# A change to a kernel

A Trainium2 kernel in raw Bass. Each change is traced through the code before it is run; then its result is given, and at the end why.

## The inputs

From the reference program:

~~~python
kernel_name = 'mk_cond_seq_d4_seqx_r2_d945b5'
~~~

The reference program's inputs, by name, type and shape:

~~~text
x: float32 [2, 2048, 512]
itok_B_0_15: int32 [2]
itok_B_34_63: int32 [2]
fside_Bx16xSxS_0: float32 [2, 16, 2048, 2048]
condB_theta: float32 [2]
condB_phi: float32 [2]
condB_safetyscore: float32 [2]
mask_Bx1xSxS_bk0: bool [2, 1, 2048, 2048]
L0_cond_down_W: float32 [128, 512]
L0_cond_down_b: float32 [128]
L0_cond_up_W: float32 [512, 128]
L0_cond_up_b: float32 [512]
L0_cond_expert_W: float32 [16, 128, 128]
L0_cond_expert_b: float32 [16, 128]
L0_cond_domain_emb: float32 [16, 128]
L0_cond_ln_gamma: float32 [512]
L0_cond_ln_beta: float32 [512]
L1_cond_W_ada: float32 [512, 1024]
L1_cond_b_ada: float32 [1024]
L1_cond_Wq: float32 [512, 512]
L1_cond_bq: float32 [512]
L1_cond_Wk: float32 [512, 512]
L1_cond_bk: float32 [512]
L1_cond_Wv: float32 [512, 512]
L1_cond_bv: float32 [512]
L1_cond_Wo: float32 [512, 512]
L1_cond_bo: float32 [512]
L1_cond_W1: float32 [512, 2048]
L1_cond_b1: float32 [2048]
L1_cond_W2: float32 [2048, 512]
L1_cond_b2: float32 [512]
L1_cond_g2: float32 [512]
L1_cond_beta2: float32 [512]
L3_cond_U: float32 [512, 32]
L3_cond_V: float32 [512, 32]
L3_cond_safety_bias: float32 [512]
L3_cond_gate_w1: float32 [128, 512]
L3_cond_gate_b1: float32 [128]
L3_cond_gate_w2: float32 [1, 128]
L3_cond_gate_b2: float32 [1]
L3_cond_resp_w: float32 [512, 32]
L3_cond_resp_b: float32 [512]
~~~

## The kernel

This version passes the check below. Parts that the changes do not touch are left out, as marked.

~~~python
import math
from contextlib import ExitStack
import numpy as np
import concourse.bass as bass
from concourse import mybir
F32 = mybir.dt.float32
F32R = mybir.dt.float32r
BF16 = mybir.dt.bfloat16
I32 = mybir.dt.int32
U8 = mybir.dt.uint8
ALU = mybir.AluOpType
ACT = mybir.ActivationFunctionType
AX = mybir.AxisListType
P = 128
D = 512
DC = D // P
HEADS = 16
HD = D // HEADS
# ... lines 19 to 23 left out
TOK = 512
TJ = TOK // P
# ... lines 26 to 37 left out
def after(eng, sem, n):
    if not isinstance(n, int) or n > 0:
        eng.wait_ge(sem, n)
def shape_constants():
# ... lines 42 to 45 left out
    out[:, C_IOTA:C_IOTA + EXPERTS] = np.arange(EXPERTS, dtype=np.float32)
    out[:, C_IDENT:C_IDENT + P] = np.eye(P, dtype=np.float32)
    out[:, C_STACK:C_STACK + 2 * HD] = np.tile(np.eye(2 * HD, dtype=np.float32), (2, 1))
# ... lines 49 to 66 stand in the diff
    def __call__(self, ins):
        self.n += 1
        ins.then_inc(self.sem, 1)
        self.eng.wait_ge(self.sem, self.base + self.n)
def setup_stage(nc, net, em):
    B = net.B
    with ExitStack() as ctx:
        def sb(name, shape, dt=F32):
            return ctx.enter_context(nc.sbuf_tensor(name, shape, dt))
        def sem(name):
            return ctx.enter_context(nc.semaphore(name))
# ... lines 78 to 130 left out
        def _(dve):
            v = nc.vector
            link = Chain(dve, s_dve, 0)
# ... lines 134 to 191 left out
            for n in range(2 * B):
                b, k = divmod(n, 2)
                dve.wait_ge(s_ada, n + 1)
                to = net.ada_scale[:, b, :] if k == 0 else net.ada_shift[:, b, :]
                ins = v.tensor_tensor(to, ps_ada[n % 2][:], b_ada[:, k * D:(k + 1) * D], ALU.add)
                ins.then_inc(s_ada_out, 1)
                if k == 0:
                    dve.wait_ge(s_ada_out, n + 1)
                    link(v.tensor_scalar(to, to, 1.0, None, ALU.add))
        @block.tensor
        def _(pe):
            pe.wait_ge(s_rep, 1)
            pe.wait_ge(s_big, 5 * 16)
            for n in range(2 * B):
                b, k = divmod(n, 2)
                after(pe, s_ada_out, n - 1)
# ... lines 208 to 211 left out
def embed_weights(nc, ctx):
    def sb(name, shape, dt=F32):
        return ctx.enter_context(nc.sbuf_tensor(name, shape, dt))
# ... lines 215 to 222 left out
    em.up_b = sb("em_up_b", [P, D])
    em.gamma = sb("em_gamma", [P, D])
    em.beta = sb("em_beta", [P, D])
    em.bv = sb("em_bv", [P, D])
    em.x_in = sb("em_x_in", [P, TJ, D])
    em.gs = [sb(f"em_gs{i}", [P, 2, DC, RANK + 1]) for i in range(2)]
    em.s_x = ctx.enter_context(nc.semaphore("em_x_in_done"))
    em.s_w = ctx.enter_context(nc.semaphore("em_weights_in"))
    em.n_w = 14
    return em
def load_embed_weights(sp, net, em):
    xv = net.given["x"].rearrange("b (t j p) d -> (b t) p j d", j=TJ, p=P)
    sp.dma_start(em.x_in[:], xv[0]).then_inc(em.s_x, 16)
# ... lines 236 to 238 left out
    for to, v in ((em.up_b, net.given["up_b"]), (em.gamma, net.given["ln_gamma"]), (em.beta, net.given["ln_beta"]), (em.bv, net.given["bv"])):
# ... lines 240 to 246 left out
def embed_stage(nc, net, em):
    B, S = net.B, net.S
    NB = S // TOK
    NT = B * NB
    MPR = B * S // P // NT
    STEPS = RANK // NT
    with ExitStack() as ctx:
        def sb(name, shape, dt=F32):
            return ctx.enter_context(nc.sbuf_tensor(name, shape, dt))
        def sem(name):
            return ctx.enter_context(nc.semaphore(name))
# ... lines 258 to 260 left out
        down_b, bqk, up_b, gamma, beta, bv = em.down_b, em.bqk, em.up_b, em.gamma, em.beta, em.bv
        x_in, gs, s_x, s_w, n_w = em.x_in, em.gs, em.s_x, em.s_w, em.n_w
        x_up = sb("em_x_up", [P, TJ, D])
# ... lines 264 to 271 stand in the diff
        qk_lo = sb("em_qk_lo", [P, 2, DC, TOK], F32R)
        v_out = sb("em_v_out", [P, HEADS, TJ, HD])
        mask_in = sb("em_mask_in", [P, MPR, S], U8)
        mask_out = sb("em_mask_out", [P, 2, S], BF16)
        stats = sb("em_stats", [P, TJ, 6])
        mv = sb("em_mv", [P, 2, TJ, 2])
        wait_cell = sb("em_wait_cell", [P, 1])
        rstd = sb("em_rstd", [P, 2, TJ])
# ... lines 280 to 297 left out
        ps_u = [ctx.enter_context(nc.psum_tensor(f"em_ps_u{i}", [P, 512], F32)) for i in range(2)]
        ps_d = ctx.enter_context(nc.psum_tensor("em_ps_d", [P, 512], F32))
        s_tr = sem("em_transposed")
# ... lines 301 to 306 left out
        s_res = sem("em_res_ready")
# ... lines 308 to 312 left out
        s_xup = sem("em_x_up_ready")
        s_mv = sem("em_moments")
        s_rs = sem("em_rstd_ready")
        s_cen = sem("em_centred")
# ... lines 317 to 330 stand in the diff
        s_mk = sem("em_masks_scaled")
        s_mk_st = [sem(f"em_masks_stored{i}") for i in range(2)]
        s_gsr = sem("em_gs_products_ready")
# ... lines 334 to 341 left out
        def batch_of(n):
            return n // NB
        def chunk_x(n, c):
            return c if n == 0 else 4 + 8 * (n - 1) + c
        def chunk_x1(n, c):
            return 8 + 8 * n + c if n < NT - 1 else 4 + 8 * n + c
        block = ctx.enter_context(nc.Block())
# ... lines 349 to 362 stand in the diff
                    after(sp, s_mk, MPR * p)
                    sp.dma_start(mask_in[:], mask_v[p]).then_inc(s_mk_in, 16)
# ... lines 365 to 372 left out
                            sp.wait_ge(s_mk, w + 1)
                            sp.dma_start(net.negm[w * P:(w + 1) * P, :], mask_out[:, i, :]).then_inc(s_mk_st[i], 16)
# ... lines 375 to 383 stand in the diff
            for i in range(2):
                sp.wait_ge(s_mk_st[i], 16 * NT * MPR // 2)
        @block.tensor
        def _(pe):
            ident = net.consts[:, C_IDENT:C_IDENT + P]
            pe.wait_ge(s_w, 16 * n_w)
            def to_columns(src, t, c):
                after(pe, s_tev, t - 1)
                for j in range(TJ):
                    last = pe.transpose(ps_t[t % 2][:, j * P:(j + 1) * P], src[:, j, c * P:(c + 1) * P], ident)
                last.then_inc(s_tr, 1)
            def x_columns(n, chunks):
                pe.wait_ge(s_x, 16 * (n + 1))
                for c in chunks:
                    to_columns(x_in, chunk_x(n, c), c)
# ... lines 399 to 405 stand in the diff
                    pe.wait_ge(s_adc, 1)
                elif g >= 3:
# ... lines 408 to 414 left out
                for k in range(DC):
                    if i == 0:
                        pe.wait_ge(s_tev, chunk_x1(p, k) + 1)
# ... lines 418 to 424 left out
            def down_project(n):
                after(pe, s_hid2, n)
                after(pe, s_gst, STEPS * n)
# ... lines 428 to 431 left out
            def expert(n):
                pe.wait_ge(s_gelu, n + 1)
                pe.matmul(ps_d[:], net.exp_w[:, batch_of(n), :], hid[:], start=True, stop=True).then_inc(s_exp, 1)
            def up_project(n, parts):
                pe.wait_ge(s_hid2, n + 1)
                for j in parts:
                    after(pe, s_res, 4 * n + j - 1)
                    pe.matmul(ps_u[j % 2][:], hid2[:, j * P:(j + 1) * P], up[:], start=True, stop=True).then_inc(s_up, 1)
            def gs_dots(n, k):
                i = STEPS * n + k
                if k == 0:
                    pe.wait_ge(s_hid2, n + 1)
                pe.wait_ge(s_gsr, i + 1)
                pe.matmul(ps_d[:, 0:2 * (RANK + 1)], ones[:], gs_part[:].rearrange("p m r -> p (m r)"),
                          start=True, stop=True).then_inc(s_dot, 1)
            def ada_columns():
                for i in range(4):
                    src = (net.ada_scale, net.ada_shift)[i % 2][:, i // 2, :]
# ... lines 450 to 453 left out
            def gs_end(k):
                if k == 0:
                    pe.wait_ge(s_gsr, RANK + 1)
                    pe.wait_ge(s_tev, chunk_x1(NT - 1, DC - 1) + 1)
# ... lines 458 to 476 left out
            for r in range(NT + 1):
                p, front, back = r - 1, r < NT, r >= 1
                if front:
                    down_project(r)
                if back:
                    project(p, 0)
                if front:
                    expert(r)
                if back:
                    project(p, 1)
                if front:
                    gs_dots(r, 0)
# ... lines 489 to 492 left out
                if back:
                    project(p, 2)
                if front:
                    up_project(r, (2, 3))
                if r == 0:
# ... lines 498 to 511 stand in the diff
                if not front:
                    gs_end(4)
                if back:
                    project(p, 7)
                if front:
                    gs_dots(r, 2)
                if back:
                    project(p, 8)
                if r + 1 < NT:
                    x_columns(r + 1, (0, 1))
                if back:
                    project(p, 9)
                if r + 1 < NT:
                    x_columns(r + 1, (2, 3))
                if front:
                    gs_dots(r, 3)
                if back:
                    project(p, 10)
                if front:
                    x1_columns(r, (0, 1))
                if back:
                    project(p, 11)
                if front:
                    x1_columns(r, (2, 3))
        @block.scalar
        def _(act):
            act.wait_ge(s_w, 16 * n_w)
            def take_x(n, chunks):
                for c in chunks:
                    t = chunk_x(n, c)
                    act.wait_ge(s_tr, t + 1)
                    act.activation(x_t[:, c, :], ps_t[t % 2][:], ACT.Copy).then_inc(s_tev, 1)
            def take_x1(n, chunks):
                b = batch_of(n)
                act.wait_ge(s_adc, 1)
                for c in chunks:
                    t = chunk_x1(n, c)
                    act.wait_ge(s_tr, t + 1)
# ... lines 550 to 552 left out
            def take_qk(p, i):
                k, c = divmod(i, 4)
                g = 12 * p + i
                act.wait_ge(s_qk, 8 * p + i + 1)
                after(act, s_split, 8 * p + i - 1)
                act.activation(qk32[:, i % 2, :], ps_q[g % 3][:], ACT.Identity,
# ... lines 559 to 564 stand in the diff
            def mask(p, j):
                w = MPR * p + j
                act.wait_ge(s_mk_in, 16 * (p + 1))
                after(act, s_mk_st[w % 2], 16 * (w // 2))
                act.activation(mask_out[:, w % 2, :], mask_in[:, j, :], ACT.Copy, scale=MASKED).then_inc(s_mk, 1)
            take_x(0, range(DC))
            for r in range(NT + 1):
                p, front, back = r - 1, r < NT, r >= 1
                if front:
                    act.wait_ge(s_down, r + 1)
                    act.activation(hid[:], ps_d[:], ACT.Gelu, bias=down_b[:, 0:1]).then_inc(s_gelu, 1)
                if back:
                    for i in range(4):
                        take_qk(p, i)
                    mask(p, 0)
                    take_qk(p, 4)
# ... lines 581 to 590 stand in the diff
                    take_x(r + 1, range(DC))
                if front:
                    take_x1(r, range(DC))
        @block.gpsimd
        def _(pool):
            step = Chain(pool, s_plink, 0)
            step(pool.memset(minus_half[:], -0.5))
            step(pool.memset(eps[:], LN_EPS))
            step(pool.memset(half_of[:], 0.5))
            step(pool.memset(gs_eps[:], GS_EPS))
            pool.wait_ge(s_w, 16 * n_w)
            def gs_norms(n, k):
                i = STEPS * n + k
                pool.wait_ge(s_n2, i + 1)
# ... lines 605 to 639 stand in the diff
            dve.wait_ge(s_w, 16 * n_w)
            unscale = 1.0 / math.sqrt(HD)
            def gs_products(src, step):
                step(v.tensor_tensor(gs_prod[:], src[:], src[:, :, :, 0:1].broadcast_to([P, 2, DC, RANK + 1]), ALU.mult))
                v.tensor_reduce(gs_part[:], gs_prod[:].rearrange("p m c r -> p m r c"), AX.X, ALU.add).then_inc(s_gsr, 1)
            dots = ps_d[:, 0:2 * (RANK + 1)].rearrange("p (m r) -> p m r", m=2)
            def gs_squares(n, k):
                dve.wait_ge(s_dot, STEPS * n + k + 1)
                v.tensor_copy(gs_norm[:, 0:2].unsqueeze(2), dots[:, :, 0:1]).then_inc(s_n2, 1)
            def gs_project(n, k):
                i = STEPS * n + k
                src, to = gs[i % 2], gs[(i + 1) % 2]
                step = Chain(dve, s_gs, i * 6 + 3)
                dve.wait_ge(s_nrm, i + 1)
                step(v.reciprocal(gs_norm[:, 2:4], gs_norm[:, 2:4]))
                over = gs_norm[:, 2:4].unsqueeze(2)
                v.tensor_tensor(gs_coef[:], dots[:, :, 1:RANK + 1], over.broadcast_to([P, 2, RANK]),
                                ALU.mult).then_inc(s_gst, 1)
                step(v.tensor_tensor(gs_col[:], src[:, :, :, 0], over.broadcast_to([P, 2, DC]), ALU.mult))
                dve.wait_ge(s_gst, i + 1)
                step(v.tensor_copy(gsq[:, :, :, i:i + 1], gs_col[:].unsqueeze(3)))
                step(v.tensor_tensor(gs_proj[:], gs_col[:].unsqueeze(3).broadcast_to([P, 2, DC, RANK]),
                                     gs_coef[:].unsqueeze(2).broadcast_to([P, 2, DC, RANK]), ALU.mult))
                step(v.tensor_tensor(to[:, :, :, 0:RANK], src[:, :, :, 1:RANK + 1], gs_proj[:], ALU.subtract))
                gs_products(to, step)
            def split(p, i):
                k, c = divmod(i, 4)
                slink = Chain(dve, s_split_link, 8 * p + i)
                dve.wait_ge(s_qk32, 8 * p + i + 1)
                if c == 0:
                    after(dve, s_qk_st[k], 32 * p)
                frm = qk32[:, i % 2, :]
                factor = unscale if k == 0 else 1.0
                slink(v.tensor_scalar(qk_hi[:, k, c, :], frm, factor, None, ALU.mult))
                v.scalar_tensor_tensor(qk_lo[:, k, c, :], frm, factor, qk_hi[:, k, c, :].bitcast(F32),
                                       ALU.mult, ALU.subtract).then_inc(s_split, 1)
# ... lines 676 to 689 stand in the diff
                v.memset(wait_cell[:], 0.0)
                for j in range(TJ):
                    last = v.bn_aggr(mv[:, half, j, :], stats[:, j, :])
                last.then_inc(s_mv, 1)
# ... lines 694 to 706 stand in the diff
                v.scalar_tensor_tensor(nmr[:], mv[:, 1, :, 0], -1.0, rstd[:, 1, :], ALU.mult, ALU.mult).then_inc(s_nmr, 1)
            def take_v(p, j):
                g = 12 * p + 8 + j
                dve.wait_ge(s_v, 4 * p + j + 1)
                if j == 0:
                    after(dve, s_v_st, 16 * p)
                v.tensor_tensor(v_out[:, :, j, :], ps_q[g % 3][:].rearrange("p (h d) -> p h d", d=HD),
                                bv[:].rearrange("p (h d) -> p h d", d=HD), ALU.add).then_inc(s_v_out, 1)
# ... lines 715 to 717 left out
            def take_end(k):
                dve.wait_ge(s_end, k + 1)
                v.tensor_copy(*ends[k]).then_inc(s_end_out, 1)
            v.memset(ones[:], 1.0)
            first = Chain(dve, s_gs, 0)
# ... lines 723 to 728 stand in the diff
                    dve.wait_ge(s_exp, r + 1)
                    after(dve, s_up, 4 * r)
                    v.tensor_scalar(hid2[:], ps_d[:], net.exp_bias[:, batch_of(r):batch_of(r) + 1], None,
                                    ALU.add).then_inc(s_hid2, 1)
                if back:
                    split(p, 0)
                if front:
                    gs_squares(r, 0)
# ... lines 737 to 740 left out
                if back:
                    split(p, 1)
                if front:
                    gs_project(r, 0)
# ... lines 745 to 748 left out
                if back:
                    split(p, 2)
# ... lines 751 to 753 left out
                if not front:
                    take_end(0)
                    take_end(1)
                if front:
                    centred(r, 0)
                    centred(r, 1)
# ... lines 760 to 804 stand in the diff
                    gs_project(r, 3)
                if back:
                    take_v(p, 3)
def attention_stage(nc, net):
    B, S = net.B, net.S
    QB = S // P
    RING = 8
    PCOLS = S - 256
    HALF = S // 2
    SPAN = RING * P
    QH = S // SPAN
# ... lines 816 to 818 left out
    KT = S // P
    CH = S // 512
# ... lines 821 to 827 left out
    with ExitStack() as ctx:
        def sb(name, shape, dt=F32):
            return ctx.enter_context(nc.sbuf_tensor(name, shape, dt))
        def sem(name):
            return ctx.enter_context(nc.semaphore(name))
        tiles = sb("at_tiles", [P, RING, S])
        k_st = [sb(f"at_k_stack{i}", [P, S], F32R) for i in range(2)]
        q_st = [sb(f"at_q_stack{i}", [P, SPAN], F32R) for i in range(2)]
        v_sb = [sb(f"at_v{i}", [P, KT, HD]) for i in range(2)]
        negm = sb("at_negmask", [P, RING, S], BF16)
# ... lines 838 to 843 left out
        ps_s = ctx.enter_context(nc.psum_tensor("at_ps_s", [P, S], F32))
# ... lines 845 to 868 left out
        def _(sp):
            bias_v = net.given["bias"].rearrange("b h (t p) k -> b h t p k", p=P)
            mask_v = net.negm.rearrange("(t p) k -> t p k", p=P)
            kv = [a.rearrange("(h d) (b s) -> h b d s", d=HD, s=S) for a in (net.k_hi, net.k_lo)]
# ... lines 873 to 882 left out
            def load_kq(n):
# ... lines 884 to 886 left out
                for part in range(4):
                    rows_of = slice(part * HD, (part + 1) * HD)
                    sp.dma_start(k_st[i][rows_of].bitcast(F32), kv[part // 2][h, b]).then_inc(s_kin[i], 16)
                    sp.dma_start(q_st[i][rows_of].bitcast(F32), qv[part % 2][h, b, qh]).then_inc(s_qin[i], 16)
# ... lines 891 to 918 left out
        def _(pool):
            for u in range(NU):
# ... lines 921 to 924 left out
                pool.tensor_tensor(tiles[:, s, 0:PCOLS], tiles[:, s, 0:PCOLS], negm[:, s, 0:PCOLS],
                                   ALU.add).then_inc(s_pool, 1)
# ... lines 927 to 1037 left out
        def _(dve):
# ... lines 1039 to 1057 left out
            def context(pr):
# ... lines 1059 to 1063 left out
                v.tensor_tensor(cx_all[:, s:s + 2, h * HD:(h + 1) * HD],
                                ps_c[:, P:P + 2 * HD].rearrange("p (j d) -> p j d", j=2),
                                rinv[:].unsqueeze(2).broadcast_to([P, 2, HD]), ALU.mult).then_inc(s_cxo, 1)
            def parts(pr):
# ... lines 1068 to 1073 left out
            for p in range(NP + 2):
# ... lines 1075 to 1085 left out
                if 1 <= p <= NP:
                    parts(p - 1)
                if u + 4 < NU:
                    scores(u + 4, 0)
def ffn_stage(nc, net):
    B, S = net.B, net.S
    NB = S // TOK
    NT = B * NB
    with ExitStack() as ctx:
        def sb(name, shape, dt=F32):
            return ctx.enter_context(nc.sbuf_tensor(name, shape, dt))
        def sem(name):
            return ctx.enter_context(nc.semaphore(name))
# ... lines 1099 to 1101 left out
        bo = sb("ff_bo", [P, D])
# ... lines 1103 to 1109 left out
        x1 = sb("ff_x1", [P, TJ, D])
        t2 = sb("ff_cols", [P, DC, TOK])
        res = sb("ff_res", [P, TJ, D])
# ... lines 1113 to 1119 left out
        stats = sb("ff_stats", [P, TJ, 6])
        mv = sb("ff_mv", [P, TJ, 2])
        wait_cell = sb("ff_wait_cell", [P, 1])
        rstd = sb("ff_rstd", [P, TJ])
# ... lines 1124 to 1128 left out
        s_cx = sem("ff_ctx_in")
        s_x1 = sem("ff_x1_in")
        s_ct = sem("ff_ctx_transposed")
# ... lines 1132 to 1137 stand in the diff
        s_n = sem("ff_norm_scaled")
        s_hn = sem("ff_norm_ready")
        s_x2 = sem("ff_x2_ready")
# ... lines 1141 to 1154 left out
        s_plink = sem("ff_pool_steps")
        s_x3_st = sem("ff_x3_stored")
        s_f_st = sem("ff_feats_stored")
        n_w = 6
# ... lines 1159 to 1170 stand in the diff
            sp.dma_start(x1[:], x1v[0]).then_inc(s_x1, 16)
            sp.dma_start(wo[:], net.given["Wo"].rearrange("(c p) n -> p c n", p=P)).then_inc(s_w, 16)
            sp.dma_start(b1[:], net.given["b1"]).then_inc(s_w, 16)
            for to, v in ((bo, net.given["bo"]), (b2, net.given["b2"]), (g2, net.given["g2"]), (beta2, net.given["beta2"])):
# ... lines 1175 to 1177 left out
            def emit(n, n0, b):
                if n0 >= 2:
                    sp.wait_ge(s_f_out, n - 1)
                    sp.dma_start(fv[n - 2], feats[:]).then_inc(s_f_st, 16)
                if n0 < NT - 1:
                    sp.wait_ge(s_ct, 4 * n + 4)
                    sp.dma_start(cx[:], cxv[n + 1]).then_inc(s_cx, 16)
                    sp.wait_ge(s_res, 4 * n + 4)
                    sp.dma_start(x1[:], x1v[n + 1]).then_inc(s_x1, 16)
                if n0 >= 1 and n0 <= NT:
                    sp.wait_ge(s_x3, 4 * n)
                    sp.dma_start(x3v[n - 1], x3[:]).then_inc(s_x3_st, 16)
            drive(sp, emit)
            sp.wait_ge(s_x3_st, 16 * NT)
            sp.wait_ge(s_f_st, 16 * NT)
        @block.tensor
        def _(pe):
            ident = net.consts[:, C_IDENT:C_IDENT + P]
            pe.wait_ge(s_w, 16 * n_w)
            def emit(n, n0, b):
                p, z = n - 1, n - 2
                front, middle, tail = n0 < NT, 1 <= n0 <= NT, n0 >= 2
                def to_columns(src, c, done):
                    for j in range(TJ):
                        last = pe.transpose(ps_t[c][:, j * P:(j + 1) * P], src[:, j, c * P:(c + 1) * P], ident)
                    last.then_inc(done, 1)
                def w1_groups(first):
                    for f in range(first, first + 8):
                        if f >= 12 or 4 <= f < 8:
                            pe.wait_ge(s_gelu, FC * p + f - 3)
                        elif f >= 8:
                            if front:
                                pe.wait_ge(s_res, 4 * n + f - 8 + 1)
# ... lines 1211 to 1222 left out
                if middle:
                    pe.wait_ge(s_hn, 4 * n)
                    for c in range(DC):
                        pe.wait_ge(s_ct_out, 4 * p + c + 1)
                        to_columns(hn, c, s_ht)
# ... lines 1228 to 1230 left out
                if tail:
                    pe.wait_ge(s_x3, 4 * z + 4)
                    for c in range(DC):
# ... lines 1234 to 1238 left out
                        to_columns(x3, c, s_xt)
# ... lines 1240 to 1248 left out
                if front:
                    pe.wait_ge(s_cx, 16 * (n + 1))
                    for c in range(DC):
# ... lines 1252 to 1255 left out
                        to_columns(cx, c, s_ct)
# ... lines 1257 to 1278 left out
            drive(pe, emit)
        @block.scalar
        def _(act):
            act.wait_ge(s_w, 16 * n_w)
            def emit(n, n0, b):
                p, z = n - 1, n - 2
                front, middle, tail = n0 < NT, 1 <= n0 <= NT, n0 >= 2
                def gelus(first):
                    for f in range(first, first + 8):
                        act.wait_ge(s_w1, FC * p + f + 1)
                        if n0 >= 2 and f == 0:
                            act.wait_ge(s_w2, 4 * (p - 1) + 4)
                        act.activation(hid[:, f, :], ps_m[f % 4][:], ACT.Gelu_apprx_sigmoid,
                                       bias=b1[:, f:f + 1]).then_inc(s_gelu, 1)
                if middle:
                    for c in range(DC):
                        act.wait_ge(s_ht, 4 * p + c + 1)
                        if n0 >= 2:
                            act.wait_ge(s_w1, FC * p)
                        act.activation(hn_t[:, c, :], ps_t[c][:], ACT.Copy).then_inc(s_ht_out, 1)
                    gelus(0)
                if tail:
                    for c in range(DC):
                        act.wait_ge(s_xt, 4 * z + c + 1)
                        act.wait_ge(s_wo, 4 * min(z + 2, NT) if n0 > NT else 4 * (z + 2))
                        act.activation(t2[:, c, :], ps_t[c][:], ACT.Copy).then_inc(s_xt_out, 1)
                    act.wait_ge(s_f, z + 1)
                    if n0 >= 3:
                        act.wait_ge(s_f_st, 16 * z)
                    act.activation(feats[:], ps_m[0][0:RANK, :], ACT.Copy).then_inc(s_f_out, 1)
                if front:
                    for c in range(DC):
                        act.wait_ge(s_ct, 4 * n + c + 1)
                        if tail:
                            act.wait_ge(s_f, z + 1)
                        elif middle:
                            act.wait_ge(s_wo, 4 * n)
                        act.activation(t2[:, c, :], ps_t[c][:], ACT.Copy).then_inc(s_ct_out, 1)
                if middle:
                    gelus(8)
            drive(act, emit)
        @block.gpsimd
        def _(pool):
            step = Chain(pool, s_plink, 0)
            step(pool.memset(minus_half[:], -0.5))
# ... lines 1324 to 1329 stand in the diff
                    if n0 >= 2:
                        pool.wait_ge(s_x3, 4 * (n - 1))
# ... lines 1332 to 1341 stand in the diff
                    for j in range(TJ):
                        pool.wait_ge(s_n, 4 * n + j + 1)
                        pool.tensor_tensor(hn[:, j, :], hn[:, j, :], beta2[:], ALU.add).then_inc(s_hn, 1)
                if middle:
                    for j in range(TJ):
                        pool.wait_ge(s_x3, 4 * (n - 1) + j + 1)
                        pool.tensor_tensor(net.sums[:, b, :], net.sums[:, b, :], x3[:, j, :], ALU.add).then_inc(s_acc, 1)
                        pool.wait_ge(s_acc, 4 * (n - 1) + j + 1)
            drive(pool, emit)
        @block.vector
        def _(dve):
            v = nc.vector
            dve.wait_ge(s_w, 16 * n_w)
            def emit(n, n0, b):
                p, z = n - 1, n - 2
# ... lines 1357 to 1366 stand in the diff
                        dve.wait_ge(s_res, 4 * n + j + 1)
                        last = v.bn_stats(stats[:, j, :], res[:, j, :])
                    link(last)
                    v.memset(wait_cell[:], 0.0)
                    for j in range(TJ):
                        last = v.bn_aggr(mv[:, j, :], stats[:, j, :])
                    last.then_inc(s_mv, 1)
                    dve.wait_ge(s_rs, n + 1)
                    if middle:
                        dve.wait_ge(s_ht, 4 * n)
                    for j in range(TJ):
                        link(v.tensor_scalar(hn[:, j, :], res[:, j, :], mv[:, j, 0:1], rstd[:, j:j + 1],
                                             ALU.subtract, ALU.mult))
                        v.tensor_tensor(hn[:, j, :], hn[:, j, :], g2[:], ALU.mult).then_inc(s_n, 1)
                if middle:
                    rot = Chain(dve, s_rot, p * 8)
                    dve.wait_ge(s_x2, p + 1)
                    if n0 >= 2:
                        dve.wait_ge(s_x3_st, 16 * p)
                        dve.wait_ge(s_acc, 4 * p)
                        dve.wait_ge(s_xt, 4 * p)
                    for j in range(TJ):
                        dve.wait_ge(s_w2, 4 * p + j + 1)
                        v.tensor_tensor(x2[:, j, :], ps_m[j][:], x2[:, j, :], ALU.add).then_inc(s_x2w, 1)
                        dve.wait_ge(s_x2w, 4 * p + j + 1)
                        x_sw = x2[:, j, :].rearrange("p (n f) -> p n f", f=2)[:, :, ::-1]
                        rot(v.tensor_tensor(swap[:].rearrange("p (n f) -> p n f", f=2), x_sw,
                                            net.rot_s[:, b, :].rearrange("p (n f) -> p n f", f=2), ALU.mult))
                        rot(v.tensor_tensor(x2[:, j, :], x2[:, j, :], net.rot_c[:, b, :], ALU.mult))
                        v.tensor_tensor(x3[:, j, :], x2[:, j, :], swap[:], ALU.add).then_inc(s_x3, 1)
                        dve.wait_ge(s_x3, 4 * p + j + 1)
            drive(dve, emit)
def output_stage(nc, net):
    B, S = net.B, net.S
    NB = S // TOK
    GH = D // 4
    BUFS = min(4, NB)
    TURNS = B * NB // BUFS
    C_Y = TJ
    with ExitStack() as ctx:
        def sb(name, shape, dt=F32):
            return ctx.enter_context(nc.sbuf_tensor(name, shape, dt))
        def sem(name):
            return ctx.enter_context(nc.semaphore(name))
# ... lines 1411 to 1477 left out
        def _(pe):
# ... lines 1479 to 1492 left out
            for b in range(B):
                with pe.Fori(b * NB // BUFS, (b + 1) * NB // BUFS) as m:
# ... lines 1495 to 1507 left out
        def _(dve):
            v = nc.vector
            link = Chain(dve, s_dve, 0)
# ... lines 1511 to 1515 left out
            link(v.tensor_tensor(resp[RANK:RANK + 1, :], resp[RANK:RANK + 1, :], extra[RANK:RANK + 1, :], ALU.add))
            dve.wait_ge(s_pool, 1)
            v.tensor_scalar(pooled[:].rearrange("p c b -> p (c b)"), ps_g[0][:, 0:DC * B], 1.0 / S, None,
                            ALU.mult).then_inc(s_pl, 1)
            dve.wait_ge(s_h1, 1)
            link(v.tensor_scalar(h1[:], ps_g[1][:, 0:B], gb1[:, 0:1], 0.0, ALU.add, ALU.max))
            v.tensor_scalar(h1[:], h1[:], gw2[:, 0:1], None, ALU.mult).then_inc(s_hr, 1)
            dve.wait_ge(s_sig, 2)
            link(v.tensor_tensor(strength[:], act_in[:], mod[:], ALU.mult))
            for b in range(B):
                last = v.tensor_scalar(resp_s[:, b, :], resp[:], strength[0:RANK + 1, b:b + 1], None, ALU.mult)
            last.then_inc(s_rs, 1)
            with dve.Fori(0, TURNS) as m:
                for i in range(BUFS):
                    dve.wait_ge(s_x3[i], 16 * m + 16)
                    for j in range(TJ):
                        dve.wait_ge(s_r, (BUFS * m + i) * TJ + j + 1)
                        v.tensor_tensor(x3[i][:, j, :], ps_r[j][:], x3[i][:, j, :], ALU.add).then_inc(s_y, 1)
def build_program(nc, t, out):
    B, S = t["x"].shape[0], t["x"].shape[1]
    def scratch(name, shape, dt=F32):
        return nc.dram_tensor(name, shape, dt, kind="Internal").ap()
    with ExitStack() as ctx:
        def sb(name, shape, dt=F32):
            return ctx.enter_context(nc.sbuf_tensor(name, shape, dt))
        net = Parts()
        net.B = B
# ... lines 1543 to 1549 stand in the diff
        net.x3 = scratch("x3", [B * S, D])
        net.feats = scratch("feats", [RANK, B * S])
        net.q_hi = scratch("q_hi", [D, B * S])
        net.q_lo = scratch("q_lo", [D, B * S])
        net.k_hi = scratch("k_hi", [D, B * S])
        net.k_lo = scratch("k_lo", [D, B * S])
        net.consts = sb("consts", [P, C_COLS])
        net.ident_bf = sb("ident_bf", [P, P], BF16)
        net.rot_c = sb("rot_c", [P, B, D])
        net.rot_s = sb("rot_s", [P, B, D])
        net.ada_scale = sb("ada_scale", [P, B, D])
        net.ada_shift = sb("ada_shift", [P, B, D])
        net.exp_w = sb("exp_w", [P, B, P])
        net.exp_bias = sb("exp_bias", [P, B])
        net.basis = sb("basis", [P, DC, RANK])
        net.sums = sb("sums", [P, B, D])
# ... lines 1566 to 1572 left out
def layout(inputs):
# ... lines 1574 to 1578 left out
    return {
# ... lines 1580 to 1583 left out
        "up_WT": flip(a["L0_cond_up_W"]), "up_b": a["L0_cond_up_b"],
# ... lines 1585 to 1589 left out
        "Wv": a["L1_cond_Wv"], "bv": a["L1_cond_bv"], "Wo": a["L1_cond_Wo"], "bo": a["L1_cond_bo"],
# ... lines 1591 to 1610 left out
~~~

## The check

Each version is built for the chip and then run in the instruction-level simulator with its race detector on. The run must end, and the outputs must be finite and agree with the reference within bounds. A version can fail by a data race, a semaphore race, a deadlock, NaN or inf, wrong values, a read of memory that it has not written, or a refusal by the build. The simulator fills memory that was never written with NaN and refuses most reads of bytes that still belong to an earlier tile.

## Change 1, to the kernel above

~~~diff
--- before.py
+++ after.py
@@ -49,18 +49,6 @@
     return out
 def rows(ap, n=P):
     return ap.rearrange("(a n) -> a n", a=1).broadcast_to([n, ap.shape[0]])
-def rounds(eng, last, batch_of, first_full, last_full, emit):
-    n = 0
-    while n <= last:
-        end = n
-        while first_full <= n and end + 1 <= last_full and batch_of(end + 1) == batch_of(n):
-            end += 1
-        if end > n:
-            with eng.Fori(n, end + 1) as i:
-                emit(i, n, batch_of(n))
-        else:
-            emit(n, n, batch_of(n))
-        n = end + 1
 class Chain:
     def __init__(self, eng, sem, base):
         self.eng, self.sem, self.base, self.n = eng, sem, base, 0
@@ -264,8 +252,7 @@
         x_t = sb("em_x_t", [P, DC, TOK])
         hid = sb("em_hid", [P, TOK])
         hid2 = sb("em_hid2", [P, TOK])
-        res = sb("em_res", [P, TJ, D])
-        x1 = sb("em_x1", [P, TJ, D])
+        rows_of = [sb(f"em_rows{i}", [P, TJ, D]) for i in range(2)]
         x1_t = [sb(f"em_x1_t{i}", [P, DC, TOK]) for i in range(2)]
         qk32 = sb("em_qk32", [P, 2, TOK])
         qk_hi = sb("em_qk_hi", [P, 2, DC, TOK], F32R)
@@ -317,14 +304,12 @@
         s_x0 = sem("em_affine_ready")
         s_nmr = sem("em_minus_mean_rstd_ready")
         s_u = sem("em_unit_rows_ready")
-        s_x1m = sem("em_x1_scaled")
-        s_x1 = sem("em_x1_ready")
         s_adt = sem("em_ada_transposed")
         s_adc = sem("em_ada_columns_ready")
         s_link = sem("em_dve_steps")
         s_plink = sem("em_pool_steps")
         s_split_link = sem("em_split_steps")
-        s_x1_st = sem("em_x1_stored")
+        s_u_st = [sem(f"em_unit_rows_stored{i}") for i in range(2)]
         s_qk_st = [sem(f"em_{a}_stored") for a in "qk"]
         s_v_st = sem("em_v_stored")
         s_mk_in = sem("em_masks_in")
@@ -349,14 +334,14 @@
         @block.sync
         def _(sp):
             xv = net.given["x"].rearrange("b (t j p) d -> (b t) p j d", j=TJ, p=P)
-            x1v = net.x1.rearrange("(t j p) d -> t p j d", j=TJ, p=P)
+            uv = net.unit.rearrange("(t j p) d -> t p j d", j=TJ, p=P)
             vv = net.v.rearrange("(t p) (h x) -> t p h x", p=P, h=HEADS)
             mask_v = net.given["mask"].rearrange("b o (t j p) k -> (b o t) p j k", j=MPR, p=P)
             negm_v = net.negm.rearrange("(t j p) k -> t p j k", j=2, p=P)
             for r in range(NT + 1):
                 p = r - 1
                 if r + 1 < NT:
-                    sp.wait_ge(s_xup, r + 1)
+                    sp.wait_ge(s_xup, 4 * r + 4)
                     sp.wait_ge(s_tr, chunk_x(r, DC - 1) + 1)
                     sp.dma_start(x_in[:], xv[r + 1]).then_inc(s_x, 16)
                 if r >= 1:
@@ -375,9 +360,10 @@
                     sp.wait_ge(s_v_out, 4 * p + 4)
                     sp.dma_start(vv[p], v_out[:].rearrange("p h j d -> p h (j d)")).then_inc(s_v_st, 16)
                 if r < NT:
-                    sp.wait_ge(s_x1, r + 1)
-                    sp.dma_start(x1v[r], x1[:]).then_inc(s_x1_st, 16)
-            sp.wait_ge(s_x1_st, 16 * NT)
+                    sp.wait_ge(s_u, 4 * r + 4)
+                    sp.dma_start(uv[r], rows_of[r % 2][:]).then_inc(s_u_st[r % 2], 16)
+            for i in range(2):
+                sp.wait_ge(s_u_st[i], 16 * NT // 2)
             sp.wait_ge(s_qk_st[0], 32 * NT)
             sp.wait_ge(s_qk_st[1], 32 * NT)
             sp.wait_ge(s_v_st, 16 * NT)
@@ -399,7 +385,7 @@
             def x1_columns(n, chunks):
                 pe.wait_ge(s_u, 4 * n + 4)
                 for c in chunks:
-                    to_columns(res, chunk_x1(n, c), c)
+                    to_columns(rows_of[n % 2], chunk_x1(n, c), c)
             def project(p, i):
                 g = 12 * p + i
                 if g == 0:
@@ -498,14 +484,15 @@
                     ada_columns()
                 if back:
                     project(p, 3)
+                if front:
+                    gs_dots(r, 1)
+                if back:
                     project(p, 4)
                 if not front:
                     gs_end(2)
                 if back:
                     project(p, 5)
-                if front:
-                    gs_dots(r, 1)
-                else:
+                if not front:
                     gs_end(3)
                 if back:
                     project(p, 6)
@@ -559,6 +546,7 @@
                                bias=bqk[:, k, c:c + 1]).then_inc(s_qk32, 1)
             def unit_rows(n):
                 act.wait_ge(s_nmr, n + 1)
+                res = rows_of[n % 2]
                 for j in range(TJ):
                     act.activation(res[:, j, :], res[:, j, :], ACT.Identity, bias=nmr[:, j:j + 1],
                                    scale=rstd[:, 1, j:j + 1]).then_inc(s_u, 1)
@@ -581,10 +569,11 @@
                     mask(p, 1)
                     take_qk(p, 5)
                     take_qk(p, 6)
+                if back:
+                    take_qk(p, 7)
                 if front:
                     unit_rows(r)
                 if back:
-                    take_qk(p, 7)
                     mask(p, 2)
                     mask(p, 3)
                 if r + 1 < NT:
@@ -605,35 +594,18 @@
                 glink = Chain(pool, s_gpool, i)
                 glink(pool.tensor_tensor(gs_norm[:, 2:4], gs_norm[:, 0:2], half_of[:], ALU.pow))
                 pool.tensor_tensor(gs_norm[:, 2:4], gs_norm[:, 2:4], gs_eps[:], ALU.add).then_inc(s_nrm, 1)
-            def add_up_bias(n):
-                pool.wait_ge(s_x, 16 * (n + 1))
-                if n >= 1:
-                    pool.wait_ge(s_res, 4 * n)
-                pool.tensor_tensor(x_up[:], x_in[:], up_b[:].unsqueeze(1).broadcast_to([P, TJ, D]),
-                                   ALU.add).then_inc(s_xup, 1)
             def root(n, half):
                 link = Chain(pool, s_plink, 4 + 2 * n + half)
                 pool.wait_ge(s_mv, 2 * n + half + 1)
                 link(pool.tensor_tensor(rstd[:, half, :], mv[:, half, :, 1], eps[:], ALU.add))
                 pool.tensor_tensor(rstd[:, half, :], rstd[:, half, :], minus_half[:], ALU.pow).then_inc(s_rs, 1)
-            add_up_bias(0)
             for r in range(NT):
-                b = batch_of(r)
                 gs_norms(r, 0)
                 root(r, 0)
                 root(r, 1)
                 gs_norms(r, 1)
-                if r + 1 < NT:
-                    add_up_bias(r + 1)
                 gs_norms(r, 2)
-                pool.wait_ge(s_u, 4 * r + 4)
-                after(pool, s_x1_st, 16 * r)
-                pool.tensor_tensor(x1[:], res[:], net.ada_scale[:, b, :].unsqueeze(1).broadcast_to([P, TJ, D]),
-                                   ALU.mult).then_inc(s_x1m, 1)
                 gs_norms(r, 3)
-                pool.wait_ge(s_x1m, r + 1)
-                pool.tensor_tensor(x1[:], x1[:], net.ada_shift[:, b, :].unsqueeze(1).broadcast_to([P, TJ, D]),
-                                   ALU.add).then_inc(s_x1, 1)
         @block.vector
         def _(dve):
             v = nc.vector
@@ -676,14 +648,18 @@
             def residual(n, j):
                 dve.wait_ge(s_up, 4 * n + j + 1)
                 if j == 0:
-                    dve.wait_ge(s_xup, n + 1)
-                    if n >= 1:
-                        dve.wait_ge(s_tr, chunk_x1(n - 1, DC - 1) + 1)
-                        dve.wait_ge(s_x1m, n)
-                v.tensor_tensor(res[:, j, :], ps_u[j % 2][:], x_up[:, j, :], ALU.add).then_inc(s_res, 1)
+                    dve.wait_ge(s_xup, 4 * n + 4)
+                    if n >= 2:
+                        dve.wait_ge(s_tr, chunk_x1(n - 2, DC - 1) + 1)
+                        dve.wait_ge(s_u_st[n % 2], 16 * (n // 2))
+                v.tensor_tensor(rows_of[n % 2][:, j, :], ps_u[j % 2][:], x_up[:, j, :], ALU.add).then_inc(s_res, 1)
+            def add_up_bias(n, parts):
+                for j in parts:
+                    dve.wait_ge(s_x, 16 * (n + 1))
+                    v.tensor_tensor(x_up[:, j, :], x_in[:, j, :], up_b[:], ALU.add).then_inc(s_xup, 1)
             def row_stats(n, half, j):
                 dve.wait_ge(s_res if half == 0 else s_x0, 4 * n + j + 1)
-                return v.bn_stats(stats[:, j, :], res[:, j, :])
+                return v.bn_stats(stats[:, j, :], rows_of[n % 2][:, j, :])
             def moments(n, half, last):
                 link = Chain(dve, s_link, 2 * n + half)
                 link(last)
@@ -694,13 +670,13 @@
             def centred(n, j):
                 if j == 0:
                     dve.wait_ge(s_mv, 2 * n + 1)
-                v.scalar_tensor_tensor(res[:, j, :], res[:, j, :], mv[:, 0, j, 0:1], gamma[:], ALU.subtract,
+                v.scalar_tensor_tensor(rows_of[n % 2][:, j, :], rows_of[n % 2][:, j, :], mv[:, 0, j, 0:1], gamma[:], ALU.subtract,
                                        ALU.mult).then_inc(s_cen, 1)
             def affine(n, j):
                 if j == 0:
                     dve.wait_ge(s_rs, 2 * n + 1)
                 dve.wait_ge(s_cen, 4 * n + j + 1)
-                v.scalar_tensor_tensor(res[:, j, :], res[:, j, :], rstd[:, 0, j:j + 1], beta[:], ALU.mult,
+                v.scalar_tensor_tensor(rows_of[n % 2][:, j, :], rows_of[n % 2][:, j, :], rstd[:, 0, j:j + 1], beta[:], ALU.mult,
                                        ALU.add).then_inc(s_x0, 1)
             def minus_mean(n):
                 dve.wait_ge(s_rs, 2 * n + 2)
@@ -723,6 +699,7 @@
             for m in range(2):
                 first(v.memset(gs[m][:, :, :, RANK:RANK + 1], 0.0))
             gs_products(gs[0], first)
+            add_up_bias(0, range(TJ))
             for r in range(NT + 1):
                 p, front, back = r - 1, r < NT, r >= 1
                 if front:
@@ -760,45 +737,47 @@
                 if back:
                     split(p, 3)
                 if front:
+                    gs_squares(r, 1)
                     centred(r, 2)
                     affine(r, 0)
                     centred(r, 3)
                     affine(r, 1)
                     row_stats(r, 1, 0)
                     affine(r, 2)
+                if back:
+                    split(p, 4)
+                if front:
+                    gs_project(r, 1)
                     row_stats(r, 1, 1)
                     affine(r, 3)
                     row_stats(r, 1, 2)
                     moments(r, 1, row_stats(r, 1, 3))
-                if back:
-                    split(p, 4)
-                if front:
-                    gs_squares(r, 1)
                 else:
                     take_end(2)
+                if back:
+                    split(p, 5)
                 if front:
                     minus_mean(r)
-                if back:
-                    split(p, 5)
-                if front:
-                    gs_project(r, 1)
                 else:
                     take_end(3)
                 if back:
                     split(p, 6)
+                if not front:
+                    take_end(4)
+                if back:
+                    split(p, 7)
                 if front:
                     gs_squares(r, 2)
-                else:
-                    take_end(4)
-                if back:
-                    split(p, 7)
+                if back:
+                    take_v(p, 0)
                 if front:
                     gs_project(r, 2)
                 if back:
-                    take_v(p, 0)
                     take_v(p, 1)
                 if front:
                     gs_squares(r, 3)
+                if r + 1 < NT:
+                    add_up_bias(r + 1, range(TJ))
                 if back:
                     take_v(p, 2)
                 if front:
@@ -1132,6 +1111,7 @@
         s_ct_out = sem("ff_ctx_t_ready")
         s_wo = sem("ff_wo_done")
         s_res = sem("ff_res_ready")
+        s_x1m = sem("ff_x1_scaled")
         s_x1b = sem("ff_x1_bias_ready")
         s_mv = sem("ff_moments")
         s_rs = sem("ff_rstd_ready")
@@ -1159,12 +1139,13 @@
         def batch_of(n):
             return min(max(n - 1, 0), NT - 1) // NB
         def drive(eng, emit):
-            rounds(eng, NT + 1, batch_of, 3, NT - 2, emit)
+            for n in range(NT + 2):
+                emit(n, n, batch_of(n))
         block = ctx.enter_context(nc.Block())
         @block.sync
         def _(sp):
             cxv = net.ctx.rearrange("(t j p) d -> t p j d", j=TJ, p=P)
-            x1v = net.x1.rearrange("(t j p) d -> t p j d", j=TJ, p=P)
+            x1v = net.unit.rearrange("(t j p) d -> t p j d", j=TJ, p=P)
             x3v = net.x3.rearrange("(t j p) d -> t p j d", j=TJ, p=P)
             fv = net.feats.rearrange("r (t n) -> t r n", n=TOK)
             sp.dma_start(cx[:], cxv[0]).then_inc(s_cx, 16)
@@ -1324,6 +1305,8 @@
             step(pool.memset(eps[:], LN_EPS))
             step(pool.memset(net.sums[:], 0.0))
             pool.wait_ge(s_w, 16 * n_w)
+            for i in range(B):
+                step(pool.tensor_tensor(net.ada_shift[:, i, :], net.ada_shift[:, i, :], bo[:], ALU.add))
             def emit(n, n0, b):
                 front, middle, tail = n0 < NT, 1 <= n0 <= NT, n0 >= 2
                 if middle:
@@ -1332,10 +1315,14 @@
                     pool.tensor_tensor(x2[:], res[:], b2[:].unsqueeze(1).broadcast_to([P, TJ, D]),
                                        ALU.add).then_inc(s_x2, 1)
                 if front:
-                    link = Chain(pool, s_plink, 3 + n)
+                    link = Chain(pool, s_plink, 3 + B + n)
                     pool.wait_ge(s_x1, 16 * (n + 1))
-                    pool.tensor_tensor(x1[:], x1[:], bo[:].unsqueeze(1).broadcast_to([P, TJ, D]),
-                                       ALU.add).then_inc(s_x1b, 1)
+                    bf = n // NB
+                    for j in range(TJ):
+                        pool.tensor_tensor(x1[:, j, :], x1[:, j, :], net.ada_scale[:, bf, :], ALU.mult).then_inc(s_x1m, 1)
+                    for j in range(TJ):
+                        pool.wait_ge(s_x1m, 4 * n + j + 1)
+                        pool.tensor_tensor(x1[:, j, :], x1[:, j, :], net.ada_shift[:, bf, :], ALU.add).then_inc(s_x1b, 1)
                     pool.wait_ge(s_mv, n + 1)
                     link(pool.tensor_tensor(rstd[:], mv[:, :, 1], eps[:], ALU.add))
                     pool.tensor_tensor(rstd[:], rstd[:], minus_half[:], ALU.pow).then_inc(s_rs, 1)
@@ -1357,10 +1344,10 @@
                 front, middle, tail = n0 < NT, 1 <= n0 <= NT, n0 >= 2
                 if front:
                     link = Chain(dve, s_link, n * (TJ + 1))
-                    dve.wait_ge(s_x1b, n + 1)
                     if middle:
                         dve.wait_ge(s_x2, n)
                     for j in range(TJ):
+                        dve.wait_ge(s_x1b, 4 * n + j + 1)
                         dve.wait_ge(s_wo, 4 * n + j + 1)
                         v.tensor_tensor(res[:, j, :], ps_m[j][:], x1[:, j, :], ALU.add).then_inc(s_res, 1)
                     for j in range(TJ):
@@ -1543,7 +1530,7 @@
         net.S = S
         net.out = out
         net.given = t
-        net.x1 = scratch("x1", [B * S, D])
+        net.unit = scratch("unit_rows", [B * S, D])
         net.v = scratch("v", [B * S // TJ, TJ * D])
         net.negm = scratch("negm", [B * S, S], BF16)
         net.ctx = scratch("ctx", [B * S, D])
~~~

### Trace

1. Hunks in order.
 - `rounds` is deleted; its printed caller is `drive` in `ffn_stage`.
 - Embed buffers: `res` and `x1` become `rows_of[0..1]`, both [P, TJ, D].
 - Embed semaphores: `s_x1m`, `s_x1`, `s_x1_st` go, and `s_u_st[0..1]` appear.
 - Embed sync: `uv` view of `net.unit`, `s_xup` threshold 4r+4, store of `rows_of[r % 2]` behind `s_u`, two final waits.
 - Embed PE: `x1_columns` reads `rows_of[n % 2]`; `gs_dots(r, 1)` moves from after `project(p, 5)` to before `project(p, 4)`.
 - Embed ACT: `unit_rows` works on `rows_of`; `take_qk(p, 7)` moves before it.
 - Embed Pool: `add_up_bias` and the two `x1` operations are removed.
 - Embed DVE: `residual`, `row_stats`, `centred`, `affine` use `rows_of`; a new per-row `add_up_bias`; the round order changes around `gs_squares`, `gs_project`, `moments` and `minus_mean`.
 - FFN: new `s_x1m`, plain loop in `drive`, load from `net.unit`, `bo` folded into `ada_shift`, scale and shift per row on Pool, `s_x1b` counted 4 per tile.
 - `net.x1` becomes `net.unit`.

2. Space and names. Two [P, TJ, D] tensors replace two of the same size, so SBUF does not grow there. `rows_of` in `load_kq` is a local of another stage. `net.unit` is declared in `build_program`, and embed writes it before FFN reads it.

3. `x_up` and `x_in`. DVE runs `add_up_bias(0, range(TJ))`, giving `s_xup` = 4. Sync at r=0 waits `s_xup` >= 4 and `s_tr` >= 4, then loads tile 1. `residual(0, 0)` waits `s_xup` >= 4, which closes the read after write. `add_up_bias(1, ...)` overwrites `x_up` after `residual(0, *)`; `row_stats(0, 0, j)` has already waited `s_res` up to 4. The order holds.

4. `rows_of` reuse. At n=2, `residual` waits `s_tr` >= `chunk_x1(0, 3) + 1` = 12 and `s_u_st[0]` >= 16, the store of tile 0. At n=3 the threshold is `s_u_st[1]` >= 16 and at n=4 it is `s_u_st[0]` >= 32. Each semaphore has only one store in flight, since the next store to that buffer depends on this wait. The final threshold `16 * NT // 2` is 8·NT, equal to NT/2 stores for an even NT.

5. Removed waits and `nmr`. Formerly `residual(n+1, 0)` waited for the transposes of tile n, which put `unit_rows(n)` before `minus_mean(n+1)`. Does `minus_mean(n+1)` now overwrite `nmr` under ACT? In DVE round n+1, `split(n, 0)` waits `s_qk32` >= 8n+1, and ACT issues that `take_qk` after `unit_rows(n)` in its strict FIFO. This orders the read before the write. `rstd[:, 1, :]` is covered by the same chain, through `s_mv` from DVE to Pool.

6. The moved `gs_dots(r, 1)` on PE. It waits `s_gsr` >= 4r+2, which `gs_products` raises at the end of `gs_project(r, 0)`. DVE has read the old `dots` by then, so `ps_d` is free. At r=0 no projection is issued, so PE reaches this matmul after `up_project(0, (2, 3))` and `ada_columns()`, and `s_dot` becomes 2.

7. The reordered DVE round against Pool, r=0 (front, not back). STEPS is 4, because k runs 0 to 3. DVE after the change, from `split(p, 3)` on:
 - `gs_squares(0, 1)`: waits `s_dot` >= 2, raises `s_n2` to 2.
 - `centred(0, 2)`, `affine(0, 0)`, `centred(0, 3)`, `affine(0, 1)`, `row_stats(0, 1, 0)`, `affine(0, 2)`.
 - `gs_project(0, 1)`: `dve.wait_ge(s_nrm, i + 1)` with i=1, so `s_nrm` >= 2.
 - `row_stats(0, 1, 1)`, `affine(0, 3)`, `row_stats(0, 1, 2)`, then `moments(r, 1, row_stats(r, 1, 3))`.
 Pool for r=0 runs `gs_norms(r, 0)`, `root(r, 0)`, `root(r, 1)`, `gs_norms(r, 1)`, an order the diff leaves as context.

8. Can `s_nrm` reach 2? `gs_norms(0, 0)` makes it 1. `root(0, 0)` needs `s_mv` >= 1 from `moments(0, 0, ...)`, the first-half moments that `centred(0, 0)` also needs, so it passes and `affine(0, 0)` can run on `s_rs` >= 1. `root(0, 1)` then executes `pool.wait_ge(s_mv, 2 * n + half + 1)`, that is `s_mv` >= 2. The only printed increment of `s_mv` in embed is `last.then_inc(s_mv, 1)` in `moments`, and the second one belongs to `moments(0, 1, ...)`, which stands after `gs_project(0, 1)` in the DVE stream.

9. The cycle. DVE is held at `s_nrm` >= 2 with the value 1. The second increment comes from `gs_norms(0, 1)`, behind `root(0, 1)` on Pool. Pool is held at `s_mv` >= 2 with the value 1, and the second increment is behind DVE's wait. Each engine takes its own stream in order, so neither can skip. The old order had `moments(r, 1, ...)` before `gs_squares(r, 1)` and `gs_project(r, 1)`, which matched Pool's order. No timing avoids this.

10. Does anything fail before this point in round 0? ACT waits at `s_nmr` >= 1, which comes from `minus_mean(0)` behind the block. PE goes on to `gs_dots(0, 2)` and waits for `s_gsr` >= 3. Sync waits for `s_u` >= 4. All stop without a conflicting access. Some of the DVE lines between `split` calls are left out, but they precede the block and the printed part places `moments(r, 1, ...)` explicitly.

11. FFN, briefly. Pool steps number 3 memsets plus B additions, and `Chain(pool, s_plink, 3 + B + n)` agrees. Row j of the shift waits `s_x1m` >= 4n+j+1, and DVE waits `s_x1b` >= 4n+j+1 per row. The `x1` reload waits `s_res` >= 4n+4. The Pool operands are all in SBUF.

12. Weighing. The buffer, store and FFN edits trace clean. The reordering of the DVE round puts `gs_project(r, 1)` ahead of the second moments while Pool keeps `root(r, 1)` ahead of `gs_norms(r, 1)`. That stops DVE and Pool in the first round on every schedule, before any other fault could be met. The forecast is a deadlock in the embed stage at r=0.

Verdict before the run: it deadlocks (chance of passing: 2 in 100).

### Result

The version deadlocked.

~~~text
DeadlockException: Deadlock detected!
simulate(): machine quiescent with 32 timeline(s) still parked — deadlock:
  core 0 I-1683: parked on SemWait { wait: SyncWait { sync_type: semaphore, id: 129, ant_name: Some("em_minus_mean_rstd_ready"), wait_mode: sem_ge_imm, wait_value: Some(1), wait_reg: None }, receive_overhead_ns: 8 }
  core 0 I-2168: parked on SemWait { wait: SyncWait { sync_type: semaphore, id: 125, ant_name: Some("em_moments"), wait_mode: sem_ge_imm, wait_value: Some(2), wait_reg: None }, receive_overhead_ns: 35 }
[cut]
~~~

## Trying a fix

Step 9 found this fault. In the message, cut after two entries, `em_moments` at 2 is Pool in `root(0, 1)`, and `em_minus_mean_rstd_ready` at 1 is ACT in `unit_rows(0)`. Pool must take `gs_norms(r, 1)` before `root(r, 1)`; restoring the DVE order would undo the change.

~~~diff
--- before.py
+++ after.py
@@ -603,6 +603,6 @@
                 gs_norms(r, 0)
                 root(r, 0)
+                gs_norms(r, 1)
                 root(r, 1)
-                gs_norms(r, 1)
                 gs_norms(r, 2)
                 gs_norms(r, 3)
~~~

`gs_norms(r, 1)` needs only `s_n2` from `gs_squares(r, 1)`, so `gs_project(r, 1)` can run; then `moments(r, 1, ...)` releases `root(r, 1)` and `minus_mean(r)`. The counts hold: both roots keep their order on `s_plink`, and the norms keep theirs on `s_gpool`. The risk left is a fault in later rounds or in the FFN stage that the deadlock hid, or one that rests on left-out lines. The printed waits there agree. Chance of passing: 87 in 100.

The patched version passed the check.

The pass confirms that Pool's order closed the cycle; it tests no hunk alone, and the patched version was not run on a chip. The patch cures the fault and gives up nothing: DVE's new order already needs `gs_norms(r, 1)` first. "Pool must" and "would undo the change" overstate: moving `moments(r, 1, ...)`, together with the `row_stats` and `affine` calls that stand between the two, back ahead of `gs_project(r, 1)` would also break the cycle, and undo only that reordering.

## Why change 1 failed

The rule comes from the code: each engine's stream meets its waits in program order, so an increment that stands behind a blocked wait cannot come until that wait is met. Before the change the same Pool order was safe, because DVE ran the second moments ahead of `gs_squares(r, 1)` and `gs_project(r, 1)`. A chip would hang as well (not run), since the Trainium skill's page "Debugging Trainium Hangs" names unsatisfiable semaphore waits as a cause.

The trace in hindsight. Steps 7 to 9 decided it and hold: they set the DVE and Pool orders side by side. The message confirms two parked waits the trace gave, one on ACT and one on Pool. DVE's wait on `s_nrm` in step 9 and the PE and sync waits in step 10 are not in the printed part of the message. Step 2's order of embed before FFN, and step 10's absence of any earlier conflict, rested partly on left-out lines; the deadlock settles only that nothing was reported before it. The patched version's pass supports the clean findings of steps 3 to 6 and 11 in the simulator only, and shows no second fault behind the first.

To carry over. When a change reorders one engine's calls in a round, write the partner engine's calls beside them and check, for each wait in the reordered stream, that its increment does not stand behind a partner's wait whose own increment comes only later in the reordered stream.
